# A change to a kernel

A Trainium2 kernel in raw Bass. Each change is traced through the code before it is run; then its result is given, and at the end why.

## The kernel

This version passes the check below. Parts that the changes do not touch are left out, as marked.

~~~python
from contextlib import ExitStack
import concourse.bass as bass
from concourse import mybir
F32 = mybir.dt.float32
F32R = mybir.dt.float32r
BF16 = mybir.dt.bfloat16
ALU = mybir.AluOpType
ACT = mybir.ActivationFunctionType
AX = mybir.AxisListType
HEADS = 16
FOCUS = 1.6
EPS = 1e-5
NEG = -3.0e38
PLACES = (
    ("xT", 2, (0, 0), (0, 0)),
    ("ffn1_2", -2, (0, 0), (0, 1)),
    ("ffn1_3", -2, (0, 2), (0, 3)),
    ("q", 2, (0, 3), (0, 4)),
    ("k", 2, (0, 4), (0, 5)),
    ("ffn2T", -2, (0, 5), (0, 7)),
    ("v", 1, (0, 7), (0, 8)),
    ("ffn2", -2, (0, 9), (0, 9)),
    ("tok_0", -1, (1, 1), (1, 1)),
    ("tok_1", -1, (1, 2), (1, 2)),
    ("rowmax1", 0, (1, 3), (1, 3)),
    ("attnT", -1, (1, 4), (1, 5)),
    ("proj", -1, (1, 6), (1, 7)),
    ("x1T", -1, (2, 5), (2, 5)),
    ("ffn0_0", -1, (2, 8), (2, 8)),
    ("ffn0_1", -1, (2, 9), (2, 9)),
    ("ffn0_2", -1, (3, 0), (3, 1)),
    ("ffn0_3", -1, (3, 1), (3, 3)),
    ("rowmax0", 1, (3, 3), (3, 4)),
    ("ffn1_0", -1, (3, 6), (3, 7)),
    ("ffn1_1", -1, (3, 8), (3, 9)),
)
BANK_USES = tuple((what, batch) for what, batch, _, _ in PLACES)
FFN2_STEPS = ((0, 5), (0, 5), (0, 6), (0, 6))
SPLIT_STEPS = {"x1T": (2, 6), "ffn0_0": (2, 9), "ffn0_1": (3, 0), "ffn0_2": (3, 2), "ffn0_3": (3, 3),
              "ffn1_0": (3, 7), "ffn1_1": (3, 9), "ffn1_2": (0, 1), "ffn1_3": (0, 4)}
MIDDLE_STEP = (1, 0)
NEGMAX_ROWS = ((3, 5), (1, 4))
LN_STATS = ((1, 8), (2, 1))
LN_VAR = ((1, 9), (2, 2))
MAX_TWICE = ((0, 1), (0, 3), (0, 5))
MAX_NONE = ((2, 1), (2, 2), (2, 7))
SUM_STEPS = (1, 3, 5, 7)
SUMS_OUT = 8
class At:
    def __init__(self, c):
        self.c = c
    def __add__(self, k):
        return At(self.c + k)
    def times(self, per, plus=0):
        return self.c * per + plus
    def of_parity(self, per, plus=0):
        return self.c // 2 * per + plus
    @property
    def parity(self):
        return self.c % 2
def block_kernel(nc, x, w_qkv, b_qkv, w_proj, b_proj, k0, k1, k2, s0, s1, s2, out):
    B, S, D = x.shape
    H, R = HEADS, D // HEADS
    P = 128
    T = S // P
    F = k0.shape[1]
    FT = F // P
    SCALE = float(R) ** -0.5
    G = 4
    STEPS = 10
    HALF = H // 2
    SLOT, ODD = 16, 25
    MAX_RING = 3
    QK_ROWS, MAX_ROW = 72, 72
    ALL_ROWS = MAX_ROW + 3
    FIRST, LAST = -2, B + 1
    assert (D, H, T, FT, R) == (128, 16, 4, 4, 8)
    def live(b):
        return 0 <= b.c < B
    used_before = {FIRST: 0}
    for n in range(FIRST, LAST + 1):
        used_before[n + 1] = used_before[n] + sum(0 <= n + d < B for _, d in BANK_USES)
    def use(n, what):
        before = [d for w, d in BANK_USES[:[w for w, _ in BANK_USES].index(what)]]
        i = used_before[n.c] + sum(0 <= n.c + d < B for d in before)
        return i % 2, i // 2 + 1
    def use_of(b, what):
        return use(b + -dict(BANK_USES)[what], what)
    with ExitStack() as ctx:
        def sb(name, shape, dt=F32):
            return ctx.enter_context(nc.sbuf_tensor(name, shape, dt))
        def sem(name):
            return ctx.enter_context(nc.semaphore(name))
        score_ps = ctx.enter_context(nc.psum_tensor("score_ps", [P, 2, S], F32))
        max_ps = ctx.enter_context(nc.psum_tensor("max_ps", [P, MAX_RING, S], F32))
        av_ps = ctx.enter_context(nc.psum_tensor("av_ps", [P, S], F32))
        bank_ps = ctx.enter_context(nc.psum_tensor("bank_ps", [P, 2, S], F32))
        ident = sb("ident", [P, P])
        ident_bf = sb("ident_bf", [P, P], BF16)
        future = sb("future", [P, S], BF16)
        mult = sb("mult", [P, T, 3])
        minus_half = sb("minus_half", [P, T])
        exp_one = sb("exp_one", [1, 1])
# ... lines 104 to 114 left out
        stack = [sb(f"stack{i}", [P, H, 2, S], BF16) for i in range(2)]
        x_in = sb("x_in", [P, T, D])
        x_res = sb("x_res", [P, T, D])
        xT = [sb(f"xT{i}", [P, S]) for i in range(2)]
# ... lines 119 to 129 left out
        attnT = sb("attnT", [P, S])
        res1 = sb("res1", [P, T, D])
# ... lines 132 to 142 left out
        res2 = sb("res2", [P, T, D])
# ... lines 144 to 159 left out
        bank_free = [sem(f"bank{i}_free") for i in range(2)]
# ... lines 161 to 175 left out
        hi_by_dve = sem("hi_by_dve")
        split_ready = sem("split_ready")
        stored = sem("stored")
        x_tok = x.rearrange("b (t p) d -> b p t d", p=P)
        out_tok = out.rearrange("b (t p) d -> b p t d", p=P)
        block = ctx.enter_context(nc.Block())
        def run(iteration):
            for n in range(FIRST, LAST + 1):
                iteration(At(n))
        def wait_full(eng, u):
            eng.wait_ge(bank_full[u[0]], u[1])
        def wait_free(eng, u):
            eng.wait_ge(bank_free[u[0]], u[1])
        def max_steps(n, g, t):
            each = [2 if (g_, t_) in MAX_TWICE else 0 if (g_, t_) in MAX_NONE else 1
                    for g_ in range(G) for t_ in range(STEPS)]
            first = sum(each[:STEPS * g + t])
            for i in range(first, first + each[STEPS * g + t]):
                quarter = i // STEPS
                b = n + 1 if quarter else n
                if live(b):
                    yield b, (quarter + 3) % G, i % STEPS
        def head(g, j):
            return HALF * (g // 2) + 2 * j + g % 2
        def last_batch(b):
            return b.c == B - 1
        def full_slot(b, k):
            return (b.c * 9 + k) % 2
        @block.sync
        def _(sp):
            sp.dma_start(x_in[:], x_tok[0]).then_inc(x_loaded, 16)
            sp.dma_start(wqk_in, w_qkv[:, 0:2 * D]).then_inc(w_loaded, 16)
            sp.dma_start(wv[:], w_qkv[:, 2 * D:3 * D]).then_inc(w_loaded, 16)
            for i in range(2):
                for half in range(2):
                    start = D * i + 64 * half
                    with nc.allow_non_contiguous_dma(reason="64 words"):
                        sp.dma_start(bqk[64 * half:64 * half + 64, i:i + 1],
                                     b_qkv[start:start + 64].rearrange("(h r) -> r h", r=R)).then_inc(w_loaded, 16)
            sp.dma_start(bv[:], b_qkv[2 * D:3 * D].partition_broadcast(P)).then_inc(w_loaded, 16)
            sp.dma_start(bp[:], b_proj.partition_broadcast(P)).then_inc(w_loaded, 16)
            sp.dma_start(wp[:], w_proj).then_inc(w_loaded, 16)
# ... lines 218 to 229 left out
            def stack_half(b, half, levels=(0, 1, 2)):
                for a in range(3):
                    for c in range(3):
                        row = R * (3 * a + c)
                        if max(a, c) in levels:
                            src = parts[b.parity][64 * half:64 * half + 64, c:3 + a + 1:3 + a - c, :]
                            sp.dma_start(stack[b.parity][row:row + R, HALF * half:HALF * half + HALF, :, :],
                                         src).then_inc(stacked[b.parity][half], 16)
            def store(b):
                sp.wait_ge(ln_step[1], b.times(4, 4))
                sp.dma_start(out_tok[b.times(1)], res2[:]).then_inc(stored, 16)
            def later_half(n):
                b = n + 1
                if not live(b) or (b.c == 0):
                    return
                sp.wait_ge(split_step, b.times(3, 3))
                if live(n + -1):
                    sp.wait_ge(scored, (n + -1).times(G * STEPS, 4 * STEPS))
                stack_half(b, 1)
# ... lines 249 to 266 left out
            def iteration(n):
                later_half(n)
                b = n + 3
                if live(b):
                    wait_full(sp, use_of(b + -1, "xT"))
                    sp.dma_start(x_in[:], x_tok[b.times(1)]).then_inc(x_loaded, 16)
                earlier_half(n)
                if live(n + 1):
                    wait_free(sp, use_of(n + 1, "rowmax0"))
                if live(n):
                    if n.c > 0:
                        wait_free(sp, use_of(n + -1, "proj"))
                    sp.dma_start(x_res[:], x_tok[n.times(1)]).then_inc(xres_loaded, 16)
                if live(n + -2):
                    store(n + -2)
# ... lines 282 to 284 left out
        def _(pool):
# ... lines 286 to 291 left out
            step += 2
            pool.wait_ge(consts_step, step)
            for t in (ident, ident_bf):
                nc.gpsimd.affine_select(out=t[:], in_=t[:], compare_op=ALU.not_equal, fill=1.0, base=0,
# ... lines 296 to 302 left out
            for h, base, sign in ((0, first_end - 1, -1), (1, -first_end, 1), (2, -second_end, 1),
                                  (1, second_end - 1, -1)):
                pool.wait_ge(consts_step, step)
                nc.gpsimd.affine_select(out=mult[:, :, h:h + 1], in_=mult[:, :, h:h + 1], compare_op=ALU.is_ge,
                                        fill=1.0, base=base, pattern=[[sign * P, T], [0, 1]],
                                        channel_multiplier=sign).then_inc(consts_step, 1)
                step += 1
            pool.wait_ge(consts_step, step)
            nc.gpsimd.memset(recip[:], 1.0).then_inc(consts_ready, 1)
            pool.wait_ge(consts_ready, 1)
            def split(b, k):
                if k == 0:
                    wait_free(pool, use_of(b, "q"))
                    wait_free(pool, use_of(b, "k"))
                else:
                    pool.wait_ge(split_step, b.times(3, k))
                pt = parts[b.parity]
                if k == 0:
                    ins = nc.gpsimd.tensor_tensor(qk[:], qk[:], pt[:, 0:4:3, :], ALU.subtract)
                else:
                    ins = nc.gpsimd.tensor_tensor(pt[:, 2:6:3, :], qk[:], pt[:, 1:5:3, :], ALU.subtract)
                ins.then_inc(split_step, 1)
            def mask(n, g, k):
# ... lines 326 to 337 left out
                last.then_inc(masked, 1)
            def low_part_by_pool(b, layer, m):
                what, k = f"ffn{layer}_{m}", 1 + FT * layer + m
                hi, whole = h_hi[layer][:, m, :], full[:, full_slot(b, k), :]
                wait_free(pool, use_of(b, what))
                nc.gpsimd.tensor_tensor(h_lo[layer][:, m, :], whole, hi.bitcast(F32),
                                        ALU.subtract).then_inc(split_ready, 1)
            def split_rowmax(b, half):
                m, r = rowmax[:, half], rowmax_rest[:, half]
# ... lines 347 to 350 left out
                nc.gpsimd.tensor_copy(hi, m).then_inc(rowmax_step, 1)
                pool.wait_ge(rowmax_step, b.times(8, 4 * half + 1))
                nc.gpsimd.tensor_tensor(r, m, hi, ALU.subtract).then_inc(rowmax_step, 1)
                pool.wait_ge(rowmax_step, b.times(8, 4 * half + 2))
                nc.gpsimd.tensor_copy(mid, r).then_inc(rowmax_step, 1)
                pool.wait_ge(rowmax_step, b.times(8, 4 * half + 3))
                nc.gpsimd.tensor_tensor(lo, r, mid, ALU.subtract).then_inc(rowmax_step, 1)
            def normalise_tokens(b, i):
                pool.wait_ge(ln_step[i], b.times(4, 3))
                nc.gpsimd.tensor_tensor(rstd[:, i, :], var_eps[:, i, :], minus_half[:],
                                        ALU.pow).then_inc(rstd_ready[i], 1)
                pool.wait_ge(rstd_ready[i], b.times(2, 1))
                nc.gpsimd.tensor_tensor(shift[:, i, :], neg_mean[:, i, :], rstd[:, i, :],
                                        ALU.mult).then_inc(rstd_ready[i], 1)
                pool.wait_ge(rstd_ready[i], b.times(2, 2))
                x = res2 if i else res1
                for t in range(T):
                    ins = nc.gpsimd.tensor_scalar(x[:, t, :], x[:, t, :], rstd[:, i, t:t + 1], shift[:, i, t:t + 1],
                                                  ALU.mult, ALU.add)
                ins.then_inc(ln_step[i], 1)
            def iteration(n):
                def low(layer, m):
                    b = n + (-2 if layer and m else -1)
                    if live(b) and not last_batch(b):
                        low_part_by_pool(b, layer, m)
                def bias_residual():
                    b = n + -1
                    if live(b):
                        pool.wait_ge(xres_loaded, b.times(16, 16))
                        nc.gpsimd.tensor_tensor(x_res[:], x_res[:], bp[:].unsqueeze(1).broadcast_to([P, T, D]),
                                                ALU.add).then_inc(xres_biased, 1)
                def split_qk(k):
                    b = n + 2
                    if live(b) and not (b.c == 0):
                        split(b, k)
                def layernorm_out(i):
                    b = n + (-2 if i else -1)
                    if live(b):
                        normalise_tokens(b, i)
                def masks(g, k):
                    if live(n):
                        mask(n, g, k)
                def rowmaxes(half):
                    b = n + (0 if half else 1)
                    if live(b):
                        split_rowmax(b, half)
                low(1, 1)
                low(1, 2)
                low(1, 3)
                masks(0, 0)
                split_qk(0)
                masks(0, 1)
                rowmaxes(1)
                masks(0, 2)
                split_qk(2)
                bias_residual()
                masks(1, 0)
                masks(1, 1)
                masks(1, 2)
                layernorm_out(0)
                masks(2, 0)
                layernorm_out(1)
                masks(2, 1)
                low(0, 0)
                masks(2, 2)
                rowmaxes(0)
                low(0, 1)
                low(0, 2)
                low(0, 3)
                masks(3, 0)
                masks(3, 1)
                low(1, 0)
                masks(3, 2)
# ... lines 424 to 426 left out
        def _(act):
# ... lines 428 to 430 left out
            def take(u, out_ap, func, **kw):
                wait_full(act, u)
                nc.scalar.activation(out_ap, bank_ps[:, u[0], :], func, **kw).then_inc(bank_free[u[0]], 1)
            def exp(n, g, t):
                act.wait_ge(scored, n.times(G * STEPS, STEPS * g + t + 1))
                if n.c == 0 and g == 0 and t == 0:
                    act.wait_ge(setup_step, 9)
                if t == 0 and not (n.c * G + g < 2):
                    act.wait_ge(summed, n.times(G, g - 1))
                nc.scalar.activation(e[g % 2][:, t, :], score_ps[:, t % 2, :], ACT.Exp,
                                     scale=SCALE).then_inc(exped, 1)
            def sums_out(b, pair):
                act.wait_ge(summed, b.times(G, 2 * pair + 2))
                if pair == 0 and b.c > 0:
                    wait_full(act, use_of(b + -1, "tok_1"))
                nc.scalar.activation(avT[:, pair, :], av_ps[:], ACT.Copy).then_inc(av_out, 1)
            def activation_out(b, k, what, func, **kw):
                if what[:3] == "ffn":
                    u = use_of(b, what)
                    wait_full(act, u)
                    nc.scalar.activation(h_hi[int(what[3])][:, int(what[5]), :], bank_ps[:, u[0], :], func, **kw)
                if b.c * 9 + k >= 2:
                    act.wait_ge(split_ready, b.times(9, k - 1))
                take(use_of(b, what), full[:, full_slot(b, k), :], func, **kw)
            def rowmax_rows(b, half):
                wait_free(act, use_of(b, f"rowmax{half}"))
                nc.scalar.dma_start(stack[b.parity][MAX_ROW:ALL_ROWS, HALF * half:HALF * half + HALF, 0, :],
                                    rowmaxT[:]).then_inc(rowmax_in[half], 16)
            def iteration(n):
                for g in range(G):
                    for t in range(STEPS):
                        if live(n):
                            exp(n, g, t)
                        if (g, t) == NEGMAX_ROWS[0] and live(n + 1):
                            rowmax_rows(n + 1, 0)
                        if (g, t) == NEGMAX_ROWS[1] and live(n):
                            rowmax_rows(n, 1)
                        if t == SUMS_OUT:
                            if g == 0 and live(n + -1):
                                sums_out(n + -1, 1)
                            if g == 2 and live(n):
                                sums_out(n, 0)
                        for what, d, _, step in PLACES:
                            b = n + d
                            if step != (g, t) or not live(b):
                                continue
                            if what[:4] == "ffn1":
                                activation_out(b, 5 + int(what[5]), what, ACT.Relu, scale=scales2[:, 1:2])
                            if what == "xT":
                                if live(b + -2):
                                    wait_full(act, use_of(b + -2, "v"))
                                take(use_of(b, what), xT[b.parity][:], ACT.Copy)
                            if what in ("q", "k"):
                                i = "qk".index(what)
                                if i == 0 and b.c > 0:
                                    act.wait_ge(split_step, b.times(3))
                                if i == 0 and b.c > 1:
                                    for half in range(2):
                                        act.wait_ge(stacked[b.parity][half], b.of_parity(9 * 16))
                                u = use_of(b, what)
                                wait_full(act, u)
                                nc.scalar.activation(parts[b.parity][:, 3 * i, :], bank_ps[:, u[0], :], ACT.Identity,
                                                     bias=bqk[:, i:i + 1])
                                take(u, qk[:, i, :], ACT.Identity, bias=bqk[:, i:i + 1])
                            if what == "ffn2T":
                                take(use_of(b, what), attnT[:], ACT.Identity, scale=scales2[:, 2:3])
                            if what == "attnT":
                                take(use_of(b, what), attnT[:], ACT.Copy)
                            if what == "x1T":
                                activation_out(b, 0, what, ACT.Copy)
                            if what[:4] == "ffn0":
                                activation_out(b, 1 + int(what[5]), what, ACT.Relu, scale=scales[:, 0:1])
                        if (g, t) == MIDDLE_STEP and live(n + 2):
                            act.wait_ge(split_step, (n + 2).times(3, 1))
                            nc.scalar.activation(parts[n.parity][:, 1:5:3, :], qk[:], ACT.Copy).then_inc(split_step, 1)
            run(iteration)
        @block.vector
        def _(dve):
            nc.vector.memset(av_ps[:], 0.0).then_inc(setup_step, 1)
            for i in range(2):
                nc.vector.memset(vaug[i][:], 0.0).then_inc(setup_step, 1)
            dve.wait_ge(w_loaded, 16 * 9)
            for i in range(2):
                for half in range(2):
# ... lines 515 to 518 left out
            last.then_inc(setup_step, 1)
            dve.wait_ge(consts_ready, 1)
            dve.wait_ge(setup_step, 4)
            for i in range(2):
                nc.vector.memset(vaug[i][:, :, :, R:R + 1], 1.0)
                last = nc.vector.memset(vaug[i][:, :, :, ODD + R:ODD + R + 1], 1.0)
            last.then_inc(setup_step, 1)
            dve.wait_ge(setup_step, 5)
            for i in range(2):
                nc.vector.tensor_copy(vaug[i][:, :, 0:2, R:R + 1], mult[:, :, 0:3:2].unsqueeze(3))
                last = nc.vector.tensor_copy(vaug[i][:, :, 0:1, ODD + R:ODD + R + 1], mult[:, :, 1:2].unsqueeze(3))
            last.then_inc(setup_step, 1)
            dve.wait_ge(ffn_loaded, 16 * 6)
            nc.vector.tensor_scalar(scales2[:], scales[:], 2.0, None, ALU.mult).then_inc(setup_step, 1)
            nc.vector.tensor_scalar(w0_half, raw0[:, F:2 * F], -2.0, None, ALU.mult).then_inc(setup_step, 1)
            dve.wait_ge(setup_step, 8)
            nc.vector.scalar_tensor_tensor(w0[:], raw0[:, 0:F], 2.0, w0_half, ALU.mult, ALU.add)
            nc.vector.tensor_scalar(w1[:].rearrange("p a n -> p (a n)"), raw1, 2.0, -1.0, ALU.mult, ALU.add)
            nc.vector.tensor_scalar(w2[:].rearrange("p a n -> p (a n)"), raw2, 2.0, -1.0, ALU.mult,
                                    ALU.add).then_inc(setup_step, 1)
            wait_free(dve, use_of(At(0), "q"))
            wait_free(dve, use_of(At(0), "k"))
            nc.vector.tensor_tensor(qk[:], qk[:], parts[0][:, 0:4:3, :], ALU.subtract).then_inc(split_step, 1)
            dve.wait_ge(split_step, 2)
            nc.vector.tensor_tensor(parts[0][:, 2:6:3, :], qk[:], parts[0][:, 1:5:3, :],
                                    ALU.subtract).then_inc(split_step, 1)
            def take_max(b, g, t):
                buf = max_ps[:, (STEPS * g + t) % MAX_RING, :]
                half, h = g // 2, G * (g % 2)
                if t == 0 and g % 2 == 0 and b.c > 0:
                    dve.wait_ge(rowmax_step, b.times(8, 4 * half - 4))
                dve.wait_ge(max_scored, b.times(G * STEPS, STEPS * g + t + 1))
                def masked_max(qt, i, col):
                    scored_block = buf[:, col:col + P * (qt + 1)]
                    return nc.vector.tensor_tensor_reduce(
                        out=scored_block, in0=scored_block, in1=future[:, P * (T - 1 - qt):S], scale=1.0, scalar=NEG,
                        op0=ALU.add, op1=ALU.max, accum_out=rowmax[:, half, qt, i:i + 1])
                if t < 4:
                    ins = masked_max(3, h + t, 0)
                elif t < 8:
                    masked_max(2, h + t - 4, 0)
                    ins = masked_max(0, h + t - 4, 3 * P)
                else:
                    masked_max(1, h + 2 * (t - 8), 0)
                    ins = masked_max(1, h + 2 * (t - 8) + 1, 2 * P)
                ins.then_inc(max_taken, 1)
            def take_rowmaxT(b, half):
                u = use_of(b, f"rowmax{half}")
                wait_full(dve, u)
                if half:
                    dve.wait_ge(rowmax_in[0], b.times(16, 16))
                elif b.c > 0:
                    dve.wait_ge(rowmax_in[1], b.times(16))
                src = bank_ps[0:3 * HALF, u[0], :].bitcast(BF16)[:, 0:S]
                nc.vector.tensor_copy(rowmaxT[:], src).then_inc(bank_free[u[0]], 1)
            def take_v(b):
                u = use_of(b, "v")
                wait_full(dve, u)
                va = vaug[b.parity]
                if b.c > 1:
                    dve.wait_ge(summed, b.times(G, -G))
                src = bank_ps[:, u[0], :].rearrange("p (t h o r) -> p t h o r", t=T, o=2, r=R)
                bias = bv[:].rearrange("p (h o r) -> p h o r", o=2, r=R)
                for o in range(2):
                    last = nc.vector.tensor_tensor(
                        va[:, :, :, ODD * o:ODD * o + R], src[:, :, :, o, :],
                        bias[:, :, o, :].unsqueeze(1).broadcast_to([P, T, HALF, R]), ALU.add)
                last.then_inc(bank_free[u[0]], 1)
                wait_free(dve, u)
                nc.vector.tensor_tensor(va[:, :, 0:2, 0:R], va[:, :, 0:2, 0:R],
                                        mult[:, :, 0:3:2].unsqueeze(3).broadcast_to([P, T, 2, R]), ALU.mult)
# ... lines 590 to 592 left out
            def normalise(b, k):
                u = use_of(b, f"tok_{k}")
                wait_full(dve, u)
                src = bank_ps[:, u[0], :].rearrange("p (h c) -> p h c", c=SLOT)
                nc.vector.reciprocal(recip[:, k, :].unsqueeze(2), src[:, :, R:R + 1]).then_inc(recip_ready, 1)
                dve.wait_ge(recip_ready, b.times(2, k + 1))
                nc.vector.tensor_tensor(attn[:, 2 * k:2 * k + 2, :].rearrange("p t (h r) -> p (t h) r", r=R),
                                        src[:, :, 0:R],
                                        recip[:, k, :].unsqueeze(2).broadcast_to([P, 2 * H, R]),
                                        ALU.mult).then_inc(bank_free[u[0]], 1)
            def layernorm_stats(b, i, src):
                wait_free(dve, use_of(b, "ffn2" if i else "proj"))
                for t in range(T):
                    ins = nc.vector.bn_stats(stats[:, t, :], src[:, t, :])
                ins.then_inc(ln_step[i], 1)
            def layernorm_var(b, i):
                dve.wait_ge(ln_step[i], b.times(4, 1))
                for t in range(T):
                    ins = nc.vector.bn_aggr(moments[:, t, :], stats[:, t, :])
                ins.then_inc(ln_step[i], 1)
                dve.wait_ge(ln_step[i], b.times(4, 2))
                nc.vector.tensor_scalar(neg_mean[:, i, :].unsqueeze(2), moments[:, :, 0:1], -1.0, None, ALU.mult)
                nc.vector.tensor_scalar(var_eps[:, i, :].unsqueeze(2), moments[:, :, 1:2], EPS, None,
                                        ALU.add).then_inc(ln_step[i], 1)
            def high_part_of_x1(b):
                wait_free(dve, use_of(b, "x1T"))
                nc.vector.tensor_copy(x1_hi[:], full[:, full_slot(b, 0), :]).then_inc(hi_by_dve, 1)
                dve.wait_ge(hi_by_dve, b.times(1, 1))
            def low_part(b, k, hi, lo):
                nc.vector.tensor_tensor(lo, full[:, full_slot(b, k), :], hi.bitcast(F32),
                                        ALU.subtract).then_inc(split_ready, 1)
            def iteration(n):
                for g in range(G):
                    for t in range(STEPS):
                        for b, quarter, step in max_steps(n, g, t):
                            take_max(b, quarter, step)
                        for what, d, _, step in PLACES:
                            b = n + d
                            if step != (g, t) or not live(b):
                                continue
                            if what[:6] == "rowmax":
                                take_rowmaxT(b, int(what[6]))
                            if what == "v":
                                take_v(b)
                            if what[:3] == "tok":
                                normalise(b, int(what[4]))
                            if what == "ffn2":
                                u = use_of(b, what)
                                wait_full(dve, u)
                                if b.c > 0:
                                    dve.wait_ge(stored, b.times(16))
                                nc.vector.tensor_tensor(
                                    res2[:].rearrange("p t d -> p (t d)"), bank_ps[:, u[0], :],
                                    res1[:].rearrange("p t d -> p (t d)"), ALU.add).then_inc(bank_free[u[0]], 1)
                            if what == "proj":
                                u = use_of(b, what)
                                wait_full(dve, u)
                                dve.wait_ge(xres_biased, b.times(1, 1))
                                nc.vector.tensor_tensor(res1[:].rearrange("p t d -> p (t d)"), bank_ps[:, u[0], :],
                                                        x_res[:].rearrange("p t d -> p (t d)"),
                                                        ALU.add).then_inc(bank_free[u[0]], 1)
                        for what, step in SPLIT_STEPS.items():
                            b = n + dict(BANK_USES)[what]
                            if step != (g, t) or not live(b):
                                continue
                            if what == "x1T":
                                high_part_of_x1(b)
                                low_part(b, 0, x1_hi[:], x1_lo[:])
                            elif last_batch(b):
                                layer, m = int(what[3]), int(what[5])
                                wait_free(dve, use_of(b, what))
                                low_part(b, 1 + FT * layer + m, h_hi[layer][:, m, :], h_lo[layer][:, m, :])
                        if (g, t) == LN_STATS[0] and live(n + -1):
                            layernorm_stats(n + -1, 0, res1)
                        if (g, t) == LN_STATS[1] and live(n + -2):
                            layernorm_stats(n + -2, 1, res2)
                        if (g, t) == LN_VAR[0] and live(n + -1):
                            layernorm_var(n + -1, 0)
                        if (g, t) == LN_VAR[1] and live(n + -2):
                            layernorm_var(n + -2, 1)
            run(iteration)
        @block.tensor
        def _(pe):
            pe.wait_ge(consts_ready, 1)
            pe.wait_ge(w_loaded, 16 * 9)
            pe.wait_ge(setup_step, 6)
            def claim(u):
                if not (isinstance(u[1], int) and u[1] == 1):
                    pe.wait_ge(bank_free[u[0]], u[1] + -1)
                return bank_ps[:, u[0], :]
            def transposes(u, sources, into=None):
                bank = claim(u)
                for i, src in enumerate(sources):
                    last = nc.tensor.transpose(bank[:, P * i:P * i + P], src, ident[:])
                last.then_inc(bank_full[u[0]], 1)
            def max_scores(b, g, t):
                i = STEPS * g + t
                st, out_ap = stack[b.parity], max_ps[:, i % MAX_RING, :]
                if t == 0 and g % 2 == 0:
                    pe.wait_ge(stacked[b.parity][g // 2], b.of_parity(9 * 16, 9 * 16))
                last_use = i - MAX_RING
                if i < MAX_RING:
                    last_use = max(j - G * STEPS for j in range(G * STEPS) if j % MAX_RING == i)
                if not (b.c == 0 and last_use < 0):
                    pe.wait_ge(max_taken, b.times(G * STEPS, last_use + 1))
                def part(h, qt, col):
                    width = P * (qt + 1)
                    return nc.tensor.matmul(out_ap[:, col:col + width], st[0:QK_ROWS, h, 0, P * qt:P * qt + P],
                                            st[0:QK_ROWS, h, 1, 0:width], start=True, stop=True)
                if t < 4:
                    last = part(G * g + t, 3, 0)
                elif t < 8:
                    part(G * g + t - 4, 2, 0)
                    last = part(G * g + t - 4, 0, 3 * P)
# ... lines 707 to 719 left out
                def part(h, kt, col):
                    width = S - P * kt
                    return nc.tensor.matmul(out_ap[:, col:col + width], st[0:ALL_ROWS, h, 1, P * kt:P * kt + P],
                                            st[0:ALL_ROWS, h, 0, P * kt:S], start=True, stop=True)
# ... lines 724 to 732 left out
            def sums(b, g, kt, order):
# ... lines 734 to 744 left out
                for j in range(G):
# ... lines 746 to 749 left out
                    elif kt == 3:
                        src = e[g % 2][:, 4 + j, 3 * P:S]
                    else:
                        src = e[g % 2][:, 8 + j // 2, 2 * P * (j % 2):2 * P * (j % 2) + 2 * P]
                    vals = vaug[b.parity][:, kt, head(g, j) // 2, (R + 1) * odd:(R + 1) * odd + ODD]
                    last = nc.tensor.matmul(av_ps[32 * j:32 * j + ODD, P * kt:S], vals, src,
                                            start=(order == 0 and not odd), stop=(order == 3 and odd == 1))
                if order == 3:
                    last.then_inc(summed, 1)
            def rowmax_transposes(b, half):
                u = use_of(b, f"rowmax{half}")
                pe.wait_ge(rowmax_step, b.times(8, 4 * half + 4))
                bank = claim(u).bitcast(BF16)
                for qt in range(T):
                    last = nc.tensor.transpose(bank[0:3 * HALF, P * qt:P * qt + P],
                                               rowmax_parts[:, half, qt].rearrange("p c h -> p (c h)"), ident_bf[:])
                last.then_inc(bank_full[u[0]], 1)
            def token_transposes(b, k):
                if k == 0:
                    pe.wait_ge(av_out, b.times(2, 2))
                transposes(use_of(b, f"tok_{k}"), [avT[:, pair, P * t:P * t + P]
                                                   for t in (2 * k, 2 * k + 1) for pair in range(2)])
            def ffn(b, what, pairs, splits=()):
                u = use_of(b, what)
                bank = claim(u)
                for i, (w, hi, lo) in enumerate(pairs):
                    if splits:
                        pe.wait_ge(split_ready, b.times(9, splits[i]))
                    nc.tensor.matmul(bank, w, hi, start=(i == 0), stop=False)
                    last = nc.tensor.matmul(bank, w, lo, start=False, stop=(i == len(pairs) - 1))
                last.then_inc(bank_full[u[0]], 1)
            def fill(n, g, t):
                b = n + -2
                for k in range(FT):
                    if (g, t) != FFN2_STEPS[k] or not live(b):
                        continue
                    u = use_of(b, "ffn2T")
                    pe.wait_ge(split_ready, b.times(9, 6 + k))
                    if k == 0:
                        claim(u)
                    bank = bank_ps[:, u[0], :]
                    nc.tensor.matmul(bank, w2[:, k, :], h_hi[1][:, k, :], start=(k == 0), stop=False)
                    last = nc.tensor.matmul(bank, w2[:, k, :], h_lo[1][:, k, :], start=False, stop=(k == FT - 1))
                    if k == FT - 1:
                        last.then_inc(bank_full[u[0]], 1)
                for what, d, step, _ in PLACES:
                    if what != "ffn2T" and step == (g, t) and live(n + d):
                        fill_bank(n + d, what)
            def fill_bank(b, what):
                u = use_of(b, what)
                if what[:6] == "rowmax":
                    rowmax_transposes(b, int(what[6]))
                if what[:4] == "ffn1":
                    m = int(what[5])
                    ffn(b, what, [(w1[:, k, P * m:P * m + P], h_hi[0][:, k, :], h_lo[0][:, k, :])
                                  for k in range(FT)], splits=(2, 3, 4, 5) if m == 0 else ())
                if what == "v":
                    bank = claim(u)
                    wait_free(pe, use_of(b, "xT"))
                    for kt in range(T):
                        last = nc.tensor.matmul(bank[:, P * kt:P * kt + P], xT[b.parity][:, P * kt:P * kt + P],
                                                wv[:], start=True, stop=True)
                    last.then_inc(bank_full[u[0]], 1)
                if what == "xT":
                    pe.wait_ge(x_loaded, b.times(16, 16))
                    transposes(u, [x_in[:, i, :] for i in range(T)])
                if what[:3] == "tok":
                    token_transposes(b, int(what[4]))
                if what in ("q", "k"):
                    bank = claim(u)
                    wait_free(pe, use_of(b, "xT"))
                    nc.tensor.matmul(bank, wqk[:, "qk".index(what), :], xT[b.parity][:],
                                     start=True, stop=True).then_inc(bank_full[u[0]], 1)
                if what == "ffn2":
                    wait_free(pe, use_of(b, "ffn2T"))
                    transposes(u, [attnT[:, P * i:P * i + P] for i in range(T)])
                if what == "attnT":
                    wait_free(pe, use_of(b, "tok_1"))
                    transposes(u, [attn[:, i, :] for i in range(T)])
                if what == "proj":
                    bank = claim(u)
                    wait_free(pe, use_of(b, "attnT"))
                    for i in range(T):
                        last = nc.tensor.matmul(bank[:, P * i:P * i + P], attnT[:, P * i:P * i + P], wp[:],
                                                start=True, stop=True)
                    last.then_inc(bank_full[u[0]], 1)
                if what == "x1T":
                    pe.wait_ge(ln_step[0], b.times(4, 4))
                    transposes(u, [res1[:, i, :] for i in range(T)])
                if what[:4] == "ffn0":
                    m = int(what[5])
                    if m == 0 and b.c == 0:
                        pe.wait_ge(setup_step, 9)
                    ffn(b, what, [(w0[:, P * m:P * m + P], x1_hi[:], x1_lo[:])], splits=(1,) if m == 0 else ())
            def iteration(n):
                for g in range(G):
                    for t in range(STEPS):
                        for b, quarter, step in max_steps(n, g, t):
                            max_scores(b, quarter, step)
                        if live(n):
                            scores(n, g, t)
                        if t in SUM_STEPS:
                            order = SUM_STEPS.index(t)
                            kt = (0, 1, 3, 2)[order]
                            if g == 0 and live(n + -1):
                                sums(n + -1, 3, kt, order)
                            if g > 0 and live(n):
                                sums(n, g - 1, kt, order)
                        fill(n, g, t)
            run(iteration)
_INS = ["L0_attn_hidden_states", "L0_attn_c_attn_w", "L0_attn_c_attn_b", "L0_attn_c_proj_w", "L0_attn_c_proj_b",
        "L0_ffn_k0", "L0_ffn_k1", "L0_ffn_k2", "L0_ffn_s0", "L0_ffn_s1", "L0_ffn_s2"]
def kernel(**inputs):
# ... lines 863 to 868 left out
    for name in _INS:
        a = _np.ascontiguousarray(inputs[name])
        arrays[f"in_{name}"] = a
        args.append(nc.dram_tensor(f"in_{name}", a.shape, _mybir.dt.from_np(a.dtype), kind="ExternalInput").ap())
    shape = arrays[f"in_{_INS[0]}"].shape
    args.append(nc.dram_tensor("out_x", shape, _mybir.dt.float32, kind="ExternalOutput").ap())
# ... lines 875 to 878 left out
~~~

## The check

Each version is built for the chip and then run in the instruction-level simulator with its race detector on. The run must end, and the outputs must be finite and agree with the reference within bounds. A version can fail by a data race, a semaphore race, a deadlock, NaN or inf, wrong values, a read of memory that it has not written, or a refusal by the build. The simulator fills memory that was never written with NaN and refuses most reads of bytes that still belong to an earlier tile. The race detector takes semaphore waits and drains, with what follows from them, as order. Queue order serves between TensorE's matmuls and transposes, except in the row-tile case below; on another engine it does not order a compute instruction's write after an earlier compute instruction's read, whatever the distance. It also counts as data races, when nothing orders them, two engines on one PSUM bank and 32-partition quadrant, reads included; two matmuls from different row tiles of one tiling mode into one bank and quadrant; and two Pool instructions in which different Q7 cores both read or both write the same 16 partitions, the cores being counted from each operand's start partition. A wait on an engine's compute instruction covers its earlier compute instructions. Most reads of SBUF or PSUM bytes last written under another tensor's name are refused, padding included.

## Change 1, to the kernel above

~~~diff
--- before.py
+++ after.py
@@ -34,14 +34,35 @@
     ("ffn1_0", -1, (3, 6), (3, 7)),
     ("ffn1_1", -1, (3, 8), (3, 9)),
 )
-BANK_USES = tuple((what, batch) for what, batch, _, _ in PLACES)
+PLACES_OF_END = (
+    ("ffn1_2", -2, (0, 0), (0, 1)),
+    ("tok_0", -1, (0, 8), (0, 8)),
+    ("tok_1", -1, (0, 9), (0, 9)),
+    ("attnT", -1, (1, 0), (1, 0)),
+    ("proj", -1, (1, 1), (1, 1)),
+    ("ffn1_3", -2, (1, 2), (1, 2)),
+    ("ffn2T", -2, (1, 3), (1, 4)),
+    ("ffn2", -2, (1, 5), (1, 5)),
+    ("x1T", -1, (2, 5), (2, 5)),
+    ("ffn0_0", -1, (2, 8), (2, 8)),
+    ("ffn0_1", -1, (2, 9), (2, 9)),
+    ("ffn0_2", -1, (3, 0), (3, 1)),
+    ("ffn0_3", -1, (3, 1), (3, 3)),
+    ("ffn1_0", -1, (3, 6), (3, 7)),
+    ("ffn1_1", -1, (3, 8), (3, 9)),
+)
+BATCH_OF = {what: batch for what, batch, _, _ in PLACES}
 FFN2_STEPS = ((0, 5), (0, 5), (0, 6), (0, 6))
+FFN2_STEPS_OF_END = ((1, 3), (1, 3), (1, 3), (1, 3))
 SPLIT_STEPS = {"x1T": (2, 6), "ffn0_0": (2, 9), "ffn0_1": (3, 0), "ffn0_2": (3, 2), "ffn0_3": (3, 3),
               "ffn1_0": (3, 7), "ffn1_1": (3, 9), "ffn1_2": (0, 1), "ffn1_3": (0, 4)}
+LAST_SPLIT_OF_END = (1, 3)
 MIDDLE_STEP = (1, 0)
 NEGMAX_ROWS = ((3, 5), (1, 4))
 LN_STATS = ((1, 8), (2, 1))
 LN_VAR = ((1, 9), (2, 2))
+LN_STATS_OF_END = ((1, 2), (2, 1))
+LN_VAR_OF_END = ((1, 2), (2, 2))
 MAX_TWICE = ((0, 1), (0, 3), (0, 5))
 MAX_NONE = ((2, 1), (2, 2), (2, 7))
 SUM_STEPS = (1, 3, 5, 7)
@@ -77,15 +98,20 @@
     assert (D, H, T, FT, R) == (128, 16, 4, 4, 8)
     def live(b):
         return 0 <= b.c < B
+    def behind_attention(n):
+        return n.c == B
+    def places(n):
+        return PLACES_OF_END if behind_attention(n) else PLACES
     used_before = {FIRST: 0}
     for n in range(FIRST, LAST + 1):
-        used_before[n + 1] = used_before[n] + sum(0 <= n + d < B for _, d in BANK_USES)
+        used_before[n + 1] = used_before[n] + sum(0 <= n + d < B for _, d, _, _ in places(At(n)))
     def use(n, what):
-        before = [d for w, d in BANK_USES[:[w for w, _ in BANK_USES].index(what)]]
+        table = places(n)
+        before = [d for _, d, _, _ in table[:[w for w, _, _, _ in table].index(what)]]
         i = used_before[n.c] + sum(0 <= n.c + d < B for d in before)
         return i % 2, i // 2 + 1
     def use_of(b, what):
-        return use(b + -dict(BANK_USES)[what], what)
+        return use(b + -BATCH_OF[what], what)
     with ExitStack() as ctx:
         def sb(name, shape, dt=F32):
             return ctx.enter_context(nc.sbuf_tensor(name, shape, dt))
@@ -199,6 +225,12 @@
             return HALF * (g // 2) + 2 * j + g % 2
         def last_batch(b):
             return b.c == B - 1
+        def res1_of(b):
+            return x_in if last_batch(b) else res1
+        def split_by_dve(b, what):
+            return last_batch(b) or (behind_attention(b + 2) and what == "ffn1_3")
+        def split_step_of(n, what):
+            return LAST_SPLIT_OF_END if behind_attention(n) and what == "ffn1_3" else SPLIT_STEPS[what]
         def full_slot(b, k):
             return (b.c * 9 + k) % 2
         @block.sync
@@ -363,7 +395,7 @@
                 nc.gpsimd.tensor_tensor(shift[:, i, :], neg_mean[:, i, :], rstd[:, i, :],
                                         ALU.mult).then_inc(rstd_ready[i], 1)
                 pool.wait_ge(rstd_ready[i], b.times(2, 2))
-                x = res2 if i else res1
+                x = res2 if i else res1_of(b)
                 for t in range(T):
                     ins = nc.gpsimd.tensor_scalar(x[:, t, :], x[:, t, :], rstd[:, i, t:t + 1], shift[:, i, t:t + 1],
                                                   ALU.mult, ALU.add)
@@ -371,7 +403,7 @@
             def iteration(n):
                 def low(layer, m):
                     b = n + (-2 if layer and m else -1)
-                    if live(b) and not last_batch(b):
+                    if live(b) and not split_by_dve(b, f"ffn{layer}_{m}"):
                         low_part_by_pool(b, layer, m)
                 def bias_residual():
                     b = n + -1
@@ -470,7 +502,7 @@
                                 sums_out(n + -1, 1)
                             if g == 2 and live(n):
                                 sums_out(n, 0)
-                        for what, d, _, step in PLACES:
+                        for what, d, _, step in places(n):
                             b = n + d
                             if step != (g, t) or not live(b):
                                 continue
@@ -626,7 +658,7 @@
                     for t in range(STEPS):
                         for b, quarter, step in max_steps(n, g, t):
                             take_max(b, quarter, step)
-                        for what, d, _, step in PLACES:
+                        for what, d, _, step in places(n):
                             b = n + d
                             if step != (g, t) or not live(b):
                                 continue
@@ -643,32 +675,37 @@
                                     dve.wait_ge(stored, b.times(16))
                                 nc.vector.tensor_tensor(
                                     res2[:].rearrange("p t d -> p (t d)"), bank_ps[:, u[0], :],
-                                    res1[:].rearrange("p t d -> p (t d)"), ALU.add).then_inc(bank_free[u[0]], 1)
+                                    res1_of(b)[:].rearrange("p t d -> p (t d)"), ALU.add).then_inc(bank_free[u[0]], 1)
                             if what == "proj":
                                 u = use_of(b, what)
                                 wait_full(dve, u)
                                 dve.wait_ge(xres_biased, b.times(1, 1))
-                                nc.vector.tensor_tensor(res1[:].rearrange("p t d -> p (t d)"), bank_ps[:, u[0], :],
+                                nc.vector.tensor_tensor(res1_of(b)[:].rearrange("p t d -> p (t d)"), bank_ps[:, u[0], :],
                                                         x_res[:].rearrange("p t d -> p (t d)"),
                                                         ALU.add).then_inc(bank_free[u[0]], 1)
-                        for what, step in SPLIT_STEPS.items():
-                            b = n + dict(BANK_USES)[what]
-                            if step != (g, t) or not live(b):
+                        for what in SPLIT_STEPS:
+                            b = n + BATCH_OF[what]
+                            if split_step_of(n, what) != (g, t) or not live(b):
                                 continue
                             if what == "x1T":
                                 high_part_of_x1(b)
                                 low_part(b, 0, x1_hi[:], x1_lo[:])
-                            elif last_batch(b):
+                            elif split_by_dve(b, what):
                                 layer, m = int(what[3]), int(what[5])
                                 wait_free(dve, use_of(b, what))
+                                if not last_batch(b):
+                                    dve.wait_ge(split_ready, b.times(9, 8))
                                 low_part(b, 1 + FT * layer + m, h_hi[layer][:, m, :], h_lo[layer][:, m, :])
-                        if (g, t) == LN_STATS[0] and live(n + -1):
-                            layernorm_stats(n + -1, 0, res1)
-                        if (g, t) == LN_STATS[1] and live(n + -2):
+                        ln_stats, ln_var = LN_STATS, LN_VAR
+                        if behind_attention(n):
+                            ln_stats, ln_var = LN_STATS_OF_END, LN_VAR_OF_END
+                        if (g, t) == ln_stats[0] and live(n + -1):
+                            layernorm_stats(n + -1, 0, res1_of(n + -1))
+                        if (g, t) == ln_stats[1] and live(n + -2):
                             layernorm_stats(n + -2, 1, res2)
-                        if (g, t) == LN_VAR[0] and live(n + -1):
+                        if (g, t) == ln_var[0] and live(n + -1):
                             layernorm_var(n + -1, 0)
-                        if (g, t) == LN_VAR[1] and live(n + -2):
+                        if (g, t) == ln_var[1] and live(n + -2):
                             layernorm_var(n + -2, 1)
             run(iteration)
         @block.tensor
@@ -781,7 +818,7 @@
             def fill(n, g, t):
                 b = n + -2
                 for k in range(FT):
-                    if (g, t) != FFN2_STEPS[k] or not live(b):
+                    if (g, t) != (FFN2_STEPS_OF_END if behind_attention(n) else FFN2_STEPS)[k] or not live(b):
                         continue
                     u = use_of(b, "ffn2T")
                     pe.wait_ge(split_ready, b.times(9, 6 + k))
@@ -792,7 +829,7 @@
                     last = nc.tensor.matmul(bank, w2[:, k, :], h_lo[1][:, k, :], start=False, stop=(k == FT - 1))
                     if k == FT - 1:
                         last.then_inc(bank_full[u[0]], 1)
-                for what, d, step, _ in PLACES:
+                for what, d, step, _ in places(n):
                     if what != "ffn2T" and step == (g, t) and live(n + d):
                         fill_bank(n + d, what)
             def fill_bank(b, what):
@@ -835,7 +872,7 @@
                     last.then_inc(bank_full[u[0]], 1)
                 if what == "x1T":
                     pe.wait_ge(ln_step[0], b.times(4, 4))
-                    transposes(u, [res1[:, i, :] for i in range(T)])
+                    transposes(u, [res1_of(b)[:, i, :] for i in range(T)])
                 if what[:4] == "ffn0":
                     m = int(what[5])
                     if m == 0 and b.c == 0:
~~~

### Trace

1. The diff, in order.
- Tables: `PLACES_OF_END` gives iteration n = B its own bank order; `BATCH_OF` replaces `BANK_USES`. New END steps are added for ffn2T, the ffn1_3 split and layernorm.
- `places(n)`, `use`, `use_of`: numbering of `bank_ps` slots and of `bank_full`/`bank_free` counts.
- `res1_of`: batch B-1 keeps its residual in `x_in` instead of `res1`.
- `split_by_dve`, `split_step_of`: the ffn1_3 low part of batch B-2 moves from Pool to DVE (`h_lo[1][:,3]`, `split_ready`).
- Pool: `normalise_tokens` and `low` follow these. ACT: loops over `places(n)`.
- DVE: ffn2, proj, splits and layernorm steps. PE: `fill` and the x1T source.

2. Are all live uses in the shorter table? At n = B, offsets 2, 1 and 0 give batches B+2, B+1 and B, none live. The omitted entries are xT, q, k, v, rowmax0 and rowmax1, all with those offsets. All 15 entries with -1 or -2 are present with the same offset, so `used_before[B+1]` counts 15 when B >= 2. A lookup of q for batch B-1 goes to n = B-3, hence to `PLACES`. Iteration B+1 also uses `PLACES`, with only the -2 entries live. Numbering closes.

3. Does PE fill in table order at n = B? Relative slots are ffn1_2 = 0, tok_0 = 1, tok_1 = 2, attnT = 3, proj = 4, ffn1_3 = 5, ffn2T = 6, ffn2 = 7, x1T = 8. PE issues at (0,0), (0,8), (0,9), (1,0), (1,1), (1,2), (1,3), (1,5), (2,5): the same order. Each claim waits for the use two back. For example ffn2T waits for proj's release, and ffn2 for ffn1_3's. `claim(u)` waits `u[1] + -1`, so fills and drains on one bank alternate and neither semaphore gets competing increments. This also keeps PE off a bank that ACT or DVE is reading, which the Trainium skill gives as a hardware collision.

4. Can tok_0 at (0,8) come too early? It waits `av_out` for `b.times(2, 2)`, that is 2B for b = B-1. PE finishes sums of group 3 at (0,7). ACT reaches `sums_out(n + -1, 1)` at (0,8), having only ffn1_2 before it. That ffn1_2 waits `split_ready` 9(B-2)+6, met by Pool's `low(1, 0)` in iteration B-1. So ACT gets there and PE proceeds. The body of `sums` is partly left out; its call sites do not move.

5. `attnT` is now written for B-1's attention before B-2's ffn2T uses it. ACT writes it at (1,0), PE reads it in proj at (1,1), ACT overwrites it at (1,4), and PE transposes it in ffn2 at (1,5). Can the overwrite meet proj's read? ACT first does `wait_full` on ffn2T, whose increment PE attaches after proj; by the check that wait covers PE's earlier proj. Proj waits for attnT's release and ffn2 for ffn2T's. The (1,0) write waits for the attnT fill, which PE issued after B-2's proj reads. Closed on both sides.

6. `split_ready` for b = B-2, base 9b. Pool at the start of iteration B does `low(1, 1)` and `low(1, 2)`, reaching 9b+7 and 9b+8; `low(1, 3)` is skipped because `behind_attention(b + 2)` holds. DVE at (1,3) does `wait_free` on ffn1_3, then `dve.wait_ge(split_ready, b.times(9, 8))`, then increments to 9b+9. The two engines' increments are therefore ordered. DVE's next ones are x1T of B-1 at 9b+10 and onward; Pool makes none for the last batch. PE's four waits 9b+6 to 9b+9 have unique meanings.

7. Is there a cycle around that? PE at (1,3) needs DVE's low part. DVE needs ACT's ffn1_3 at (1,2), which needs PE's ffn1_3 fill at (1,2) and 9b+7 from Pool. DVE's 9b+8 needs Pool's `low(1, 2)`, which needs ACT at (0,1). DVE's earlier proj at (1,1) needs `xres_biased`, which Pool raises after those lows; its x_res load was issued in iteration B-1, where SP's proj wait is for B-2. All arrows point backward: no cycle.

8. Buffers of the moved split. `h_lo[1][:,3]` was last read by B-3's ffn2T on PE; DVE's wait on ffn1_3's release passes through ACT's wait on a later PE fill. `full` slot (9b+8)%2 is reused by ffn0_0 of B-1, k = 1, after ACT waits 9(b+1)+0 = 9b+9, DVE's own increment. x1T uses the other slot after waiting 9b+8. Operands `hi.bitcast(F32)` and `lo` have the form that DVE already took for the last batch. Closed.

9. Residuals. Proj of B-1 at (1,1) would overwrite `res1` before B-2's ffn2 reads it at (1,5). The diff sends it to `x_in`, while B-2's ffn2 takes `res1`. Is `x_in` free? Its last printed DMA is for batch B-1, since `b = n + 3` must be live. PE waits `x_loaded` for it, transposes it, and only much later fills proj; DVE's `wait_full` on proj covers those reads and, through PE's wait, the DMA. `x_in` is `[P, T, D]` F32 exactly like `res1`, and the whole of it is written by proj.

10. Readers of the new `x_in`: bn_stats after `wait_free` on proj; Pool's in-place normalisation after `ln_step[0]` 4b+3; x1T after 4b+4; and ffn2 at n = B+1, after a PE fill later than x1T. Each names it through `res1_of(b)`, with b = B-1. No printed consumer of that batch still names `res1`: the normalise, stats, x1T, proj and ffn2 sites all changed.

11. Layernorm at (1,2): stats and var share the step, but `layernorm_stats` precedes `layernorm_var` in program order, and var waits 4b+1, then 4b+2. DVE order alone does not protect `stats` and `moments`. The second norm's stats at (2,1) rewrites `stats` after the 4b+2 wait covered the first bn_aggr. Its bn_aggr rewrites `moments` after waiting `ln_step[1]` 4(B-2)+1, an increment of a later DVE instruction, which covers the earlier tensor_scalar reads. Closed.

12. Pool runs `layernorm_out(0)` then `layernorm_out(1)`. The first needs DVE (1,2), the second DVE (2,2), which follows ffn2 at (1,5). DVE's ffn2 waits `stored` 16(B-2), from SP's store of B-3 in iteration B-1. PE's x1T at (2,5) needs only the first. No cycle. The final iteration has B-1's ffn1_2, ffn1_3, ffn2T and ffn2 in the old order, with `x_in` as ffn2's residual.

13. Riskiest is the proj write into `x_in`, closed by DVE's `wait_full(dve, u)` after PE's transposes, and by no live load following batch B-1's. `earlier_half` and the allocation lines are partly left out, so another user of `x_in` there cannot be excluded; nothing printed shows one. No fault was found, so the forecast is a pass.

Verdict before the run: it passes the check (chance of passing: 88 in 100).

### Result

The version passed the check. It also gave the right result on a Trainium2 chip.

## Why change 1 passed

A near version failed with a data race:

~~~text
RaceCondition: Single-core race (core 0)
READ(res1) without proper synchronization with prior op WRITE(res1) which is Pool instruction #745, but this READ is only synchronized with Pool instructions through #742.
Prior Instruction I-1914 :  PL TensorScalarPtr wait:S[rstd1_ready]>=32 out=[dt.float32@res1_set:[[512, 128], [1, 128]]] in=[dt.float32@res1_set:[[512, 128], [1, 128]], dt.float32@rstd_set:[[8, 128], [1, 1]], dt.float32@shift_set:[[8, 128], [1, 1]]] op0=AluOpType.mult reverse0=False op1=AluOpType.add reverse1=False apply_transpose=False is_tensor_scalar_addr=False is_scalar_tensor_tensor=False is_tensor_tensor_scan=False negate_second_output=False 
[cut]
~~~

From that version to this one:

~~~diff
--- before.py
+++ after.py
@@ -226,4 +226,6 @@
         def last_batch(b):
             return b.c == B - 1
+        def res1_of(b):
+            return x_in if last_batch(b) else res1
         def split_by_dve(b, what):
             return last_batch(b) or (behind_attention(b + 2) and what == "ffn1_3")
@@ -394,5 +396,5 @@
                                         ALU.mult).then_inc(rstd_ready[i], 1)
                 pool.wait_ge(rstd_ready[i], b.times(2, 2))
-                x = res2 if i else res1
+                x = res2 if i else res1_of(b)
                 for t in range(T):
                     ins = nc.gpsimd.tensor_scalar(x[:, t, :], x[:, t, :], rstd[:, i, t:t + 1], shift[:, i, t:t + 1],
@@ -674,10 +676,10 @@
                                 nc.vector.tensor_tensor(
                                     res2[:].rearrange("p t d -> p (t d)"), bank_ps[:, u[0], :],
-                                    res1[:].rearrange("p t d -> p (t d)"), ALU.add).then_inc(bank_free[u[0]], 1)
+                                    res1_of(b)[:].rearrange("p t d -> p (t d)"), ALU.add).then_inc(bank_free[u[0]], 1)
                             if what == "proj":
                                 u = use_of(b, what)
                                 wait_full(dve, u)
                                 dve.wait_ge(xres_biased, b.times(1, 1))
-                                nc.vector.tensor_tensor(res1[:].rearrange("p t d -> p (t d)"), bank_ps[:, u[0], :],
+                                nc.vector.tensor_tensor(res1_of(b)[:].rearrange("p t d -> p (t d)"), bank_ps[:, u[0], :],
                                                         x_res[:].rearrange("p t d -> p (t d)"),
                                                         ALU.add).then_inc(bank_free[u[0]], 1)
@@ -699,5 +701,5 @@
                             ln_stats, ln_var = LN_STATS_OF_END, LN_VAR_OF_END
                         if (g, t) == ln_stats[0] and live(n + -1):
-                            layernorm_stats(n + -1, 0, res1)
+                            layernorm_stats(n + -1, 0, res1_of(n + -1))
                         if (g, t) == ln_stats[1] and live(n + -2):
                             layernorm_stats(n + -2, 1, res2)
@@ -871,5 +873,5 @@
                 if what == "x1T":
                     pe.wait_ge(ln_step[0], b.times(4, 4))
-                    transposes(u, [res1[:, i, :] for i in range(T)])
+                    transposes(u, [res1_of(b)[:, i, :] for i in range(T)])
                 if what[:4] == "ffn0":
                     m = int(what[5])
~~~

The danger is the reordered end. In `PLACES_OF_END`, proj of B-1 comes at (1,1), ahead of ffn2 of B-2 at (1,5). ffn2 still needs the normalised `res1` of B-2. `return x_in if last_batch(b) else res1` keeps the two batches apart, and all five uses go through it.

Without it, the near version failed. The printed write waits `rstd1_ready` for 32. With `b.times(2, 2)` that is batch 15, the last one if B is 16, which is not printed; its target `res1` makes it the first layernorm. The message does not name the read. It is likely ffn2 of B-2 on DVE, which waits on no later Pool instruction. #742 is likely the bias_residual add that proj waited for through `xres_biased`. Two rstd instructions then lead to #745. From the code, proj had already overwritten B-2's residual, so the values would be wrong as well (not run).

The rule that decides is the checker's: a read needs a wait that covers another engine's write. In the kernel before the change, ffn2 at (0,9) preceded proj at (1,7), so one `res1` sufficed.

`x_in` is free because no live batch is loaded after B-1, and `wait_full` on proj covers PE's transposes of it.

The trace in hindsight. The forecast was right. Step 9 decided it: it named the overwrite of `res1` at (1,1) before the read at (1,5), and the `x_in` switch that prevents it. Step 10 confirmed that every consumer follows the switch. Recounted: 15 end entries, 9b+9 after DVE's moved split, 16(B-2) for `stored`. Steps 4 and 13 touched left-out lines, `sums`, `earlier_half` and the allocations. The pass settles for this run step 13's doubt about another user of `x_in`; the chip's right result is a separate finding for the values.

To carry over. When a reordered schedule lets one batch's write fall between an earlier batch's write and its last read of a shared buffer, check that the two batches have separate buffers and that every reader and writer follows the switch.
